# A change to a kernel

A Trainium2 kernel in raw Bass. Each change is traced through the code before it is run; then its result is given, and at the end why.

## The inputs

From the reference program:

~~~python
kernel_name = 'mk_vit_tower_d1_tok_img768_r4_075182'
~~~

The reference program's inputs, by name, type and shape:

~~~text
x: float32 [16, 3, 112, 112]
L0_tok_W_lin: float32 [192, 768]
L0_tok_b_lin: float32 [192]
L0_attn_Wqkv: float32 [576, 192]
L0_attn_Wp: float32 [192, 192]
L0_attn_bp: float32 [192]
L0_attn_w_q: float32 [12, 16]
L0_attn_w_k: float32 [12, 16]
L0_ffn_w_router: float32 [192, 8]
L0_ffn_wi: float32 [8, 192, 768]
L0_ffn_wo: float32 [8, 768, 192]
~~~

## The kernel

This version passes the check below. Parts that the changes do not touch are left out, as marked.

~~~python
from contextlib import ExitStack
import numpy as np
import concourse.bass as bass
from concourse import mybir
F32 = mybir.dt.float32
F32R = mybir.dt.float32r
BF16 = mybir.dt.bfloat16
ALU = mybir.AluOpType
ACT = mybir.ActivationFunctionType
AX = mybir.AxisListType
IMAGES, N_TOK, D = 16, 49, 192
PATCH = 768
KT = PATCH // 128
HEADS, HD = 12, 16
SCALE = float(HD) ** -0.5
EPS = 1e-5
E, F, CAP = 8, 768, 30
G, S = 8, 98
GH = G // 2
TH = GH * S
DA, DB = 128, 64
FT = F // 128
HS = GH * CAP
SLOTS = G * CAP
EC = E * CAP
NB = 12
B_COLS = 4 * N_TOK
A_COLS = 2 * B_COLS
QKV_J = DA + DB + DB + DB
QKV_W = 3 * QKV_J
SMALL = {}
def _place(name, width, at=[0]):
    SMALL[name] = (at[0], width)
    at[0] += width
_place("bias", D)
_place("ident", 128)
_place("eps", 2)
_place("power", 2)
# ... lines 39 to 41 left out
SMALL_FIRST = SMALL["wqk"][0] + SMALL["wqk"][1]
# ... lines 43 to 48 left out
_place("ones", S)
_place("rank", GH * E)
_place("iota", CAP)
SMALL_W = sum(w for _, w in SMALL.values())
WO = F
WEXP = WO + FT * D
def build(nc, x_in, wtok_in, wqkv_in, small_in, wexp_in, wexp_b_in, out):
    ctx = ExitStack()
    with ctx:
        def sb(name, shape, dt=F32, scope=ctx):
            return scope.enter_context(nc.sbuf_tensor(name, shape, dt))
        def sem(name):
            return ctx.enter_context(nc.semaphore(name))
        ps = ctx.enter_context(nc.psum_tensor("ps", [128, 8, 512], F32))
        small = sb("small", [128, SMALL_W])
        def const(name, rows=128):
            at, w = SMALL[name]
            return small[0:rows, at:at + w]
        filler = sb("filler", [128, 512], BF16)
        tri = sb("tri", [S, S], BF16)
        ones = sb("ones", [S, S], BF16)
        blk = sb("blk", [128, 4, 128])
        h = sb("h", [S, G, D])
        xn = sb("xn", [S, G, D])
        stats = sb("stats", [S, G, 6])
        moments = sb("moments", [S, G, 2])
        var = sb("var", [S, G])
        rstd = sb("rstd", [S, G])
        minus_mean = sb("minus_mean", [S, G])
        ln_bias = sb("ln_bias", [S, G])
        ACT_NORMS = (3, 4, 5)
        xn2t_a = sb("xn2t_a", [128, G, S])
        xn2t_b = sb("xn2t_b", [DB, G, S])
        x_lo = sb("x_lo", [S, G, D + DB], F32R)
        shifted = sb("shifted", [S, G, E])
        ex = sb("ex", [S, G, E])
        ex2 = sb("ex2", [S, G, E])
        ranked = sb("ranked", [S, G, E])
        ranked2 = sb("ranked2", [S, G, E])
        chosen = sb("chosen", [S, 2, 2, GH * E], BF16)
        slot2 = sb("slot2", [S, 2, 2, GH * E])
        slot = sb("slot", [S, 2, GH * E])
        gate = sb("gate", [S, 2, 3, GH * E])
        cols = sb("cols", [S, 2, 6, GH])
        disp = sb("disp", [S, G, EC], F32R)
        comb = sb("comb", [S, G, EC])
        comb7 = sb("comb7", [S, G, HS])
        ei = [sb(f"ei_{p}", [128, 2, E, SLOTS], F32R) for p in ("hi", "lo")]
        raw = sb("raw", [128, 2, WEXP])
        raw_b = sb("raw_b", [DB, 2, F])
        w = [sb(f"wexp{i}", [128, 2, WEXP], F32R) for i in range(2)]
        w_b = [sb(f"wexp_b{i}", [128, F], F32R) for i in range(2)]
        early = ExitStack()
        wqkv_hi = sb("wqkv_hi", [128, 2, QKV_W], F32R, early)
        wqkv_lo = sb("wqkv_lo", [128, 2, QKV_W], F32R, early)
        xnt_a = [sb(f"xnt_a_{p}", [128, G * S], F32R, early) for p in ("hi", "lo")]
        xnt_b = sb("xnt_b", [128, G * S], F32R, early)
        acol = sb("acol", [128, 2, 2, 5, NB], F32, early)
        def attention_tensors(half, names):
            return {n: sb(f"{n}{half}", [128, NB, N_TOK], F32, early) for n in names}
        att = [attention_tensors(0, "q"), attention_tensors(1, "")]
        unsplit = ExitStack()
        wqkv = sb("wqkv", [128, 2, QKV_W], F32, unsplit)
        unsplit.close()
        att[0].update(attention_tensors(0, "kvew"))
        embedding = ExitStack()
        x = sb("x", [128, 4, KT, 2 * S], F32, embedding)
        wtok = sb("wtok", [128, KT, D], F32, embedding)
        embedding.close()
        att[1].update(attention_tensors(1, "qkvew"))
        x_hi = sb("x_hi", [S, G, D + DB], F32R, early)
        early.close()
        h_hi = [sb(f"h_hi{i}", [128, FT, SLOTS], F32R) for i in range(2)]
        h_lo = [sb(f"h_lo{i}", [128, FT, SLOTS], F32R) for i in range(2)]
        y = sb("y", [HS, 2, 2, D])
        y_all = sb("y_all", [HS, 2, G, D])
        res = sb("res", [S, G, D])
        combT = sb("combT", [HS, G, 2, S])
        comb7T = sb("comb7T", [HS, G, S])
        y_low = sb("y_low", [HS, 2, D])
        x_loaded = [sem(f"x_loaded{c}") for c in range(5)]
        wtok_loaded = [sem(f"wtok_loaded{c}") for c in range(2)]
        filler_ready = sem("filler_ready")
        small_loaded = sem("small_loaded")
        wqkv_loaded = sem("wqkv_loaded")
        tables_loaded = sem("tables_loaded")
        qkv_hi = sem("qkv_hi")
        qkv_lo = sem("qkv_lo")
        biased = sem("biased")
        cast_ready = sem("cast_ready")
        blk_ready = sem("blk_ready")
        tok_ready = sem("tok_ready")
        added = sem("added")
# ... lines 142 to 166 left out
        tr2_ready = sem("tr2_ready")
        xn2t_ready = sem("xn2t_ready")
        router_ready = sem("router_ready")
        x_hi_ready = sem("x_hi_ready")
# ... lines 171 to 181 left out
        gate_step = sem("gate_step")
        comb_ready = sem("comb_ready")
        ei_hi_psum = sem("ei_hi_psum")
        ei_lo_psum = sem("ei_lo_psum")
        ei_hi_ready = sem("ei_hi_ready")
        ei_lo_ready = [sem(f"ei_lo_ready{i}") for i in range(2)]
        combT_psum = sem("combT_psum")
        combT_ready = sem("combT_ready")
        comb7_zero = sem("comb7_zero")
        comb7_ready = sem("comb7_ready")
        comb7T_psum = sem("comb7T_psum")
        comb7T_ready = sem("comb7T_ready")
        y_low_held = sem("y_low_held")
        wi_loaded = [sem(f"wi_loaded{i}") for i in range(2)]
        wo_loaded = [sem(f"wo_loaded{i}") for i in range(2)]
        wi_hi = sem("wi_hi")
        wi_lo = sem("wi_lo")
        wi_b_lo = sem("wi_b_lo")
        wo_hi = sem("wo_hi")
        wo_lo = sem("wo_lo")
        hid_psum = sem("hid_psum")
        hid_hi = sem("hid_hi")
        hid_lo = sem("hid_lo")
        y_psum = sem("y_psum")
        y_held = sem("y_held")
        y_moved = [sem(f"y_moved{i}") for i in range(2)]
        mix_psum = sem("mix_psum")
        res_ready = sem("res_ready")
        stored = sem("stored")
        block = ctx.enter_context(nc.Block())
        def blocks(bank):
            quads = ps[:, bank:bank + 2, :].rearrange("p b (h c) -> p (b h) c", h=2)[:, 0:NB // 4, 0:B_COLS]
            return quads.rearrange("p b (s n) -> p b s n", n=N_TOK)
        def a_blocks(bank):
            return ps[:, bank, :].rearrange("p (h c) -> p h c", h=2)[:, :, 0:B_COLS]
        def quads(t):
            return t.rearrange("p (b s) n -> p b s n", b=NB // 4)
        def spread(col):
            return col.rearrange("p (b s) -> p b s", b=NB // 4).unsqueeze(3).broadcast_to([128, NB // 4, 4, N_TOK])
        def normed(g, norm):
            p = norm * GH + g // 2
            by_act = [n in ACT_NORMS for n in range(p + 1)]
            return (xn_by_act, xn_by_dve)[not by_act[p]], 2 * (by_act.count(by_act[p]) - 1) + g % 2 + 1
        EMBED_BANK = 0
        TURN_BANK = 2
        PROJ_BANK = {"q": (4, 0), "k": (6, 6), "v": (4, 0)}
        LOGIT_BANK = ((2, 2), (6, 6))
        OUT_BANK = (4, 0)
        DISP_BANK = (4, 6, 2)
        Y_BANK = (6, 0)
        MIX_BANK = 2
        COMBT_BANK = (2, 6)
        COMB7T_BANK = 4
        def y_banks(e):
            bank = Y_BANK[e == E - 1]
            return ps[0:HS, bank:bank + 2, :]
        def dispatched(g, part):
            return ps[:, DISP_BANK[g % 3] + part, 0:2 * EC].rearrange("p (k e c) -> p k e c", k=2, e=E)
        def slots_of(t, g):
            return t[:, :, :, g * CAP:g * CAP + CAP]
        @block.sync
        def _(sp):
            half_k = KT // 2
            wtok_v = wtok_in.rearrange("p (k d) -> p k d", k=KT)
            x_v = x_in.rearrange("c p (k t) -> c p k t", k=KT)
            for k in (0, half_k):
                sp.dma_start(wtok[:, k:k + half_k, :], wtok_v[:, k:k + half_k, :]).then_inc(wtok_loaded[k // half_k], 16)
                sp.dma_start(x[:, 0, k:k + half_k], x_v[0, :, k:k + half_k]).then_inc(x_loaded[k // half_k], 16)
            sp.dma_start(small[:, 0:SMALL_FIRST], small_in[:, 0:SMALL_FIRST]).then_inc(small_loaded, 16)
            sp.dma_start(x[:, 1], x_v[1]).then_inc(x_loaded[2], 16)
            sp.dma_start(wqkv[:].rearrange("p k d -> p (k d)"), wqkv_in).then_inc(wqkv_loaded, 16)
            sp.dma_start(small[:, SMALL_FIRST:], small_in[:, SMALL_FIRST:]).then_inc(tables_loaded, 16)
            sp.dma_start(x[:, 2], x_v[2]).then_inc(x_loaded[3], 16)
            sp.dma_start(x[:, 3], x_v[3]).then_inc(x_loaded[4], 16)
            def load_in(e):
                sp.dma_start(raw[:, e % 2, 0:WO], wexp_in[e, :, 0:WO]).then_inc(wi_loaded[e % 2], 16)
                sp.dma_start(raw_b[:, e % 2, :], wexp_b_in[e]).then_inc(wi_loaded[e % 2], 16)
            def load_out(e):
                sp.dma_start(raw[:, e % 2, WO:WEXP], wexp_in[e, :, WO:WEXP]).then_inc(wo_loaded[e % 2], 16)
            def move_y(e):
                sp.wait_ge(y_held, e + 1)
                dst = y_all[CAP * (e % 4):CAP * (e % 4) + CAP, e // 4].rearrange("c (h g) d -> c h g d", h=2)
                for g in range(GH):
                    sp.dma_start(dst[:, :, g, :], y[g * CAP:g * CAP + CAP, e % 2]).then_inc(y_moved[e % 2], 16)
            for e in range(2):
                load_in(e)
                load_out(e)
            for e in range(2, E):
                sp.wait_ge(wi_hi, e - 1)
                sp.wait_ge(wi_lo, e - 1)
                sp.wait_ge(wi_b_lo, e - 1)
                load_in(e)
                sp.wait_ge(wo_hi, e - 1)
                sp.wait_ge(wo_lo, e - 1)
                load_out(e)
                if e >= 3:
                    move_y(e - 3)
            for e in range(E - 3, E - 1):
# ... lines 280 to 286 left out
        def _(pe):
            def mm(o, a, b, first, last):
                return nc.tensor.matmul(o, a, b, start=first, stop=last)
            def mm3(o, a, b, first, last):
                mm(o, a[0], b[0], first, False)
                mm(o, a[0], b[1], False, False)
                return mm(o, a[1], b[0], False, last)
            def embed(g):
                if g > 0 and g % 2 == 0:
                    pe.wait_ge(x_loaded[g // 2 + 1], 16)
                if g >= 2:
                    pe.wait_ge(added, g - 1)
                for k in range(KT):
                    if g == 0 and k % (KT // 2) == 0:
                        pe.wait_ge(wtok_loaded[k // (KT // 2)], 16)
                        pe.wait_ge(x_loaded[k // (KT // 2)], 16)
                    last = mm(ps[0:S, EMBED_BANK + g % 2, 0:D], x[:, g // 2, k, (g % 2) * S:(g % 2) * S + S],
                              wtok[:, k, :], k == 0, k == KT - 1)
                last.then_inc(tok_ready, 1)
            def transposed(g, done):
                b = TURN_BANK + g % 2
                nc.tensor.transpose(ps[0:DA, b, 0:S], xn[:, g, 0:DA], const("ident", S)[:, 0:S])
                nc.tensor.transpose(ps[0:DB, b, 128:128 + S], xn[:, g, DA:D], const("ident", S)[:, 0:S]).then_inc(done, 1)
            def turn(g):
                pe.wait_ge(*normed(g, 0))
                if g in (4, 5):
                    pe.wait_ge(att_shift[0], 1)
                elif g >= 2:
                    pe.wait_ge(xnt_lo_ready, g - 1)
                transposed(g, tr_ready)
            def project(j, half):
# ... lines 318 to 326 left out
                if half == 0:
                    pe.wait_ge(qkv_lo, 1 if j == "q" else 3)
                w0 = QKV_J * n
                t0 = TH * half
                def product(o, at, tokens, first, last):
                    hi, lo = (t[:, :, w0 + at:w0 + at + 128] for t in (wqkv_hi, wqkv_lo))
                    x_a, x_b = [t[:, tokens] for t in xnt_a], xnt_b[:, tokens]
                    mm3(o, (hi[:, 0, :], lo[:, 0, :]), x_a, first, False)
                    mm(o, hi[:, 1, :], x_b, False, False)
                    return mm(o, lo[:, 1, :], x_b, False, last)
                product(a_blocks(bank), 0, slice(t0, t0 + A_COLS), True, True)
                o = ps[:, bank + 1, 0:B_COLS]
                product(o, DA + DB, slice(t0, t0 + B_COLS), True, False)
                product(o, DA, slice(t0 + B_COLS, t0 + A_COLS), False, True).then_inc(proj_ready[j], 1)
            def logits(stage, half):
                bank = LOGIT_BANK[stage][half]
                if stage == 0:
# ... lines 344 to 346 left out
                    src = att[half]["q"]
                else:
                    pe.wait_ge(proj_held["k"], half + 1)
                    pe.wait_ge(kq_ready, half + 1)
# ... lines 351 to 353 left out
                mm(ps[:, bank + 1, 0:B_COLS], blk[:, 2 * stage + 1, :], src[:, A_COLS:], True,
                   True).then_inc(att_logits[stage], 1)
            def fill(n, bank=7):
                for _ in range(n):
                    mm(ps[:, bank, :], filler[:, 0:128], filler[:], True, True)
            def acc(o, a, b, first, last):
                return nc.tensor.matmul(o, a, b, start=first, stop=last, skip_group_check=True)
            def out_operands(t, g):
                t = t[:].rearrange("p s n -> p (s n)")
                r, c = DB * (g // 2), A_COLS + g % 2 * S
                return t[:, g * S:g * S + S], t[r:r + DB, c:c + S], r
            def residual_q(half):
                bank = OUT_BANK[half]
                pe.wait_ge(proj_held["v"], half + 1)
                for g in range(GH):
                    q_a, q_b, r = out_operands(att[half]["q"], g)
                    o = ps[0:S, bank + g // 2, g % 2 * D:g % 2 * D + D]
                    acc(o[:, 0:DA], q_a, const("ident"), g % 2 == 0, False)
                    acc(o[:, DA:D], q_b, const("ident")[r:r + DB, r:r + DB], False, False)
            def attention_out(half):
                bank = OUT_BANK[half]
                pe.wait_ge(u_ready, half + 1)
                for g in range(GH):
                    o = ps[0:S, bank + g // 2, g % 2 * D:g % 2 * D + D]
                    u_a, u_b, r = out_operands(att[half]["w"], g)
                    acc(o, u_a, const("wp_a"), False, False)
                    last = acc(o, u_b, const("wp_b")[r:r + DB, :], False, g % 2 == 1)
                    if g % 2 == 1:
                        last.then_inc(attn_out, 1)
            def turn2(g):
                pe.wait_ge(*normed(g, 1))
                if g < 2:
                    pe.wait_ge(att_shift[0], 2)
                else:
                    pe.wait_ge(xn2t_ready, g - 1)
                transposed(g, tr2_ready)
            def router(p):
                for gg in (2 * p, 2 * p + 1):
                    pe.wait_ge(xn2t_ready, gg + 1)
                    at = gg % GH * E
                    o = ps[0:S, OUT_BANK[p // 2], at:at + E]
                    mm(o, xn2t_a[:, gg, :], const("router_a"), True, False)
                    last = mm(o, xn2t_b[:, gg, :], const("router_b", DB), False, True)
                last.then_inc(router_ready, 1)
            def cumulate(half):
                bank = OUT_BANK[half] + 1
                pe.wait_ge(first_ready, half + 1)
                mm(ps[0:S, bank, 0:GH * E], tri[:], chosen[:, half, 0, :], True, True)
                mm(ps[0:S, bank, GH * E:2 * GH * E], ones[:], chosen[:, half, 0, :], True, False)
                pe.wait_ge(choice_ready, half + 1)
                mm(ps[0:S, bank, GH * E:2 * GH * E], tri[:], chosen[:, half, 1, :], False, True).then_inc(cum_ready, 1)
            def dispatch(g):
                pe.wait_ge(x_lo_ready, g // 2 + 1)
                pe.wait_ge(disp_ready, g // 2 + 1)
                if g == 0:
                    pe.wait_ge(cum_used, 1)
                elif g == 2:
                    pe.wait_ge(xn2t_ready, G)
                elif g >= 3:
                    pe.wait_ge(ei_hi_ready, g - 2)
                    pe.wait_ge(ei_lo_ready[(g - 3) // GH], (g - 3) % GH + 1)
                for i, (part, done) in enumerate(((x_hi, ei_hi_psum), (x_lo, ei_lo_psum))):
                    for c in range(2):
                        last = mm(ps[:, DISP_BANK[g % 3] + i, c * EC:c * EC + EC], part[:, g, c * 128:c * 128 + 128],
                                  disp[:, g, :], True, True)
                    last.then_inc(done, 1)
            def turn_comb(half):
                pe.wait_ge(comb_ready, half + 1)
                if half == 0:
                    pe.wait_ge(xn2t_ready, G)
                else:
                    pe.wait_ge(cum_used, 2)
                for q in range(4):
                    g = GH * half + q
                    b = COMBT_BANK[half] + q // 2
                    for s in range(2):
                        c = (q % 2 * 2 + s) * 128
                        rows = (HS, HS - CAP)[s]
                        last = nc.tensor.transpose(ps[0:rows, b, c:c + S], comb[:, g, s * HS:s * HS + rows],
                                                   const("ident", S)[:, 0:S])
                last.then_inc(combT_psum, 1)
            def turn_comb7():
                pe.wait_ge(comb7_ready, 2)
                for g in range(G):
                    last = nc.tensor.transpose(ps[0:HS, COMB7T_BANK + g // GH, g % GH * 128:g % GH * 128 + S],
                                               comb7[:, g, :], const("ident", S)[:, 0:S])
                last.then_inc(comb7T_psum, 1)
            def expert_in(e, pairs=range(FT // 2)):
                pe.wait_ge(wi_hi, e + 1)
                pe.wait_ge(wi_lo, e + 1)
                pe.wait_ge(wi_b_lo, e + 1)
                buf = e % 2
                for pair in pairs:
                    for t in range(2):
                        f = 2 * pair + t
                        o = ps[:, 3 * buf + pair, t * SLOTS:t * SLOTS + SLOTS]
                        mm3(o, [w[buf][:, p, f * 128:f * 128 + 128] for p in range(2)], [p[:, 0, e, :] for p in ei], True, False)
                        mm(o, w_b[buf][:, f * 128:f * 128 + 128], ei[0][:, 1, e, :], False, False)
                        last = mm(o, w_b[buf][:, f * 128:f * 128 + 128], ei[1][:, 1, e, :], False, True)
                    last.then_inc(hid_psum, 1)
            def expert_out(e, buf):
                pe.wait_ge(wo_hi, e + 1)
                pe.wait_ge(wo_lo, e + 1)
                pe.wait_ge(hid_hi, 3 * (e + 1))
                pe.wait_ge(hid_lo, 3 * (e + 1))
                for half in range(2):
                    bank = ps[0:HS, Y_BANK[e == E - 1] + half, 0:2 * D]
                    for f in range(FT):
                        cols = slice(half * HS, half * HS + HS)
                        wo = w[buf][:, :, WO + f * D:WO + f * D + D]
                        acc(bank.rearrange("p (h d) -> p h d", h=2), h_hi[buf][:, f, cols], wo, f == 0, False)
                        last = acc(bank[:, 0:D], h_lo[buf][:, f, cols], wo[:, 0, :], False, f == FT - 1)
                last.then_inc(y_psum, 1)
            def mixed(g):
                return ps[0:S, MIX_BANK + g // 2, g % 2 * 256:g % 2 * 256 + D]
            pe.wait_ge(filler_ready, 1)
            fill(11)
            embed(0)
            embed(1)
            embed(2)
            embed(3)
            pe.wait_ge(small_loaded, 16)
            turn(0)
            turn(1)
            embed(4)
            turn(2)
            turn(3)
            embed(5)
            project("q", 0)
            project("k", 0)
            logits(0, 0)
            embed(6)
# ... lines 486 to 492 left out
            residual_q(0)
            project("q", 1)
            project("k", 1)
            logits(0, 1)
            project("v", 1)
            pe.wait_ge(tables_loaded, 16)
            attention_out(0)
            residual_q(1)
            logits(1, 1)
            pe.wait_ge(att_shift[1], 2)
            fill(3)
            pe.wait_ge(att_exp[1], 2)
            fill(5)
            turn2(0)
            turn2(1)
            fill(2)
            attention_out(1)
            turn2(2)
            turn2(3)
            router(0)
            router(1)
            fill(4)
            turn2(4)
            turn2(5)
            fill(1)
            router(2)
            fill(2)
            turn2(6)
            turn2(7)
            fill(1)
            router(3)
            pe.wait_ge(cast_ready, 2)
            cumulate(0)
            fill(3, 7)
            dispatch(0)
            pe.wait_ge(route_shift, 2)
            fill(1, 0)
            dispatch(1)
            fill(4, 0)
            cumulate(1)
            fill(2, 0)
            dispatch(2)
            fill(1, 0)
            dispatch(3)
            dispatch(4)
            dispatch(5)
            fill(1, 0)
            dispatch(6)
            fill(1, 0)
            dispatch(7)
            pe.wait_ge(ei_hi_ready, G)
            pe.wait_ge(ei_lo_ready[0], GH)
            pe.wait_ge(ei_lo_ready[1], GH)
            turn_comb(0)
            expert_in(0, (0,))
            turn_comb7()
            expert_in(0, (1,))
            turn_comb(1)
            pe.wait_ge(combT_ready, 1)
            expert_in(0, (2,))
            for e in range(E - 1):
                if e == 0:
                    pe.wait_ge(comb7T_ready, 1)
                else:
                    pe.wait_ge(hid_lo, 3 * e)
                expert_in(e + 1)
                if e == 0:
                    pe.wait_ge(combT_ready, 2)
                else:
                    pe.wait_ge(y_held, e)
                expert_out(e, e % 2)
            pe.wait_ge(hid_lo, 3 * E)
            pe.wait_ge(y_moved[0], 16 * GH * 2)
            pe.wait_ge(y_moved[1], 16 * GH * 2)
            for g in range(G):
                acc(mixed(g), combT[:, g, 0, :], y_all[:, 0, g, :], g % 2 == 0, False)
            expert_out(E - 1, (E - 1) % 2)
            pe.wait_ge(y_moved[0], 16 * GH * 4)
            pe.wait_ge(y_moved[1], 16 * GH * 3)
            n = HS - CAP
            for g in range(G):
                acc(mixed(g), combT[0:n, g, 1, :], y_all[0:n, 1, g, :], False, False)
            pe.wait_ge(y_held, E)
            for g in range(G):
                last = acc(mixed(g), comb7T[:, g, :], y[:, (E - 1) % 2, g // GH, :], False, g % 2 == 1)
                if g % 2 == 1:
                    last.then_inc(mix_psum, 1)
        @block.scalar
        def _(act):
            def copy_turned(g, ready, to_a, to_b, bank, done, count):
                act.wait_ge(ready, count)
                nc.scalar.activation(to_a, ps[0:DA, bank, 0:S], ACT.Copy)
                nc.scalar.activation(to_b, ps[0:DB, bank, 128:128 + S], ACT.Copy).then_inc(done, 1)
            def hold(j, half):
                bank = PROJ_BANK[j][half]
                act.wait_ge(proj_ready[j], half + 1)
                nc.scalar.activation(quads(att[half][j][:]), blocks(bank), ACT.Copy).then_inc(proj_held[j], 1)
            def att_exps(stage, half):
                act.wait_ge(att_shift[stage], half + 1)
                e = att[half]["e"]
                nc.scalar.activation(e[:], e[:], ACT.Exp).then_inc(att_exp[stage], 1)
            def turned1(g):
                bank, cols = TURN_BANK + g % 2, slice(g * S, g * S + S)
                act.wait_ge(tr_ready, g + 1)
                nc.scalar.activation(xnt_a[0][:, cols], ps[0:DA, bank, 0:S], ACT.Copy)
                nc.scalar.activation(xnt_b[0:DB, cols], ps[0:DB, bank, 128:128 + S], ACT.Copy).then_inc(xnt_hi_ready, 1)
            def split_qkv(j):
                cols = slice(QKV_J * j, QKV_J * j + QKV_J)
                nc.scalar.activation(wqkv_hi[:, :, cols], wqkv[:, :, cols], ACT.Copy).then_inc(qkv_hi, 1)
            def turned2(g):
                copy_turned(g, tr2_ready, xn2t_a[:, g, :], xn2t_b[:, g, :], TURN_BANK + g % 2, xn2t_ready, g + 1)
            def norm_apply(p):
                act.wait_ge(ln_bias_ready, p - ACT_NORMS[0] + 1)
                for i in range(2):
                    g = 2 * (p % GH) + i
                    nc.scalar.activation(xn[:, g, :], h[:, g, :], ACT.Identity, bias=ln_bias[:, g:g + 1],
                                         scale=rstd[:, g:g + 1]).then_inc(xn_by_act, 1)
            def split_x(p):
                act.wait_ge(*normed(2 * p + 1, 1))
                gs = slice(2 * p, 2 * p + 2)
                nc.scalar.activation(x_hi[:, gs, 0:D], xn[:, gs, :], ACT.Copy)
                nc.scalar.activation(x_hi[:, gs, D:], xn[:, gs, DA:], ACT.Copy).then_inc(x_hi_ready, 1)
            def route_exps(half):
                act.wait_ge(route_shift, half + 1)
                gs = slice(GH * half, GH * half + GH)
                nc.scalar.activation(ex[:, gs, :], shifted[:, gs, :], ACT.Exp).then_inc(route_exp, 1)
            def slots_hi(g):
                act.wait_ge(ei_hi_psum, g + 1)
                nc.scalar.activation(slots_of(ei[0], g), dispatched(g, 0), ACT.Copy).then_inc(ei_hi_ready, 1)
            def slots_lo(g):
                act.wait_ge(ei_lo_psum, g + 1)
                nc.scalar.activation(slots_of(ei[1], g), dispatched(g, 1), ACT.Copy).then_inc(ei_lo_ready[0], 1)
            def split_in(e):
                act.wait_ge(wi_loaded[e % 2], 2 * 16 * (e // 2 + 1))
                if e >= 2:
                    act.wait_ge(hid_psum, 3 * (e - 1))
                nc.scalar.activation(w_b[e % 2][0:DB, :], raw_b[:, e % 2, :], ACT.Copy)
                nc.scalar.activation(w[e % 2][:, 0, 0:WO], raw[:, e % 2, 0:WO], ACT.Copy).then_inc(wi_hi, 1)
            def split_out(e):
                act.wait_ge(wo_loaded[e % 2], 16 * (e // 2 + 1))
                if e >= 2:
                    act.wait_ge(y_psum, e - 1)
                nc.scalar.activation(w[e % 2][:, 0, WO:WEXP], raw[:, e % 2, WO:WEXP], ACT.Copy).then_inc(wo_hi, 1)
            def hidden_hi(e, pairs=range(FT // 2)):
                for pair in pairs:
                    act.wait_ge(hid_psum, 3 * e + pair + 1)
                    if e >= 2 and pair == 0:
                        act.wait_ge(y_psum, e - 1)
                    nc.scalar.activation(h_hi[e % 2][:, 2 * pair:2 * pair + 2, :],
                                         ps[:, 3 * (e % 2) + pair, 0:2 * SLOTS].rearrange("p (t s) -> p t s", t=2),
                                         ACT.Relu).then_inc(hid_hi, 1)
            def turned_comb(half):
                act.wait_ge(combT_psum, half + 1)
                for s in range(2):
                    rows = (HS, HS - CAP)[s]
                    src = ps[0:rows, COMBT_BANK[half]:COMBT_BANK[half] + 2, :]
                    src = src.rearrange("p b (g e s) -> p b g e s", g=2, e=2)[:, :, :, s, 0:S]
                    dst = combT[0:rows, GH * half:GH * half + GH, s, :].rearrange("p (b g) s -> p b g s", b=2)
                    last = nc.scalar.activation(dst, src, ACT.Copy)
                last.then_inc(combT_ready, 1)
            def turned_comb7():
                act.wait_ge(comb7T_psum, 1)
                src = ps[0:HS, COMB7T_BANK:COMB7T_BANK + 2, :].rearrange("p b (g s) -> p b g s", g=GH)[:, :, :, 0:S]
                nc.scalar.activation(comb7T[:].rearrange("p (b g) s -> p b g s", b=2), src, ACT.Copy)\
                    .then_inc(comb7T_ready, 1)
            def low_y(e):
                act.wait_ge(y_psum, e + 1)
                if e >= 1:
                    act.wait_ge(y_held, e)
                nc.scalar.activation(y_low[:], y_banks(e)[:, :, D:2 * D], ACT.Copy).then_inc(y_low_held, 1)
# ... lines 663 to 720 left out
        def _(dve):
            def norm_stats(p):
                g0 = 2 * (p % GH)
                for i in range(2):
                    (embedded, attended)[p // GH](g0 + i)
                for i in range(2):
                    dve.wait_ge(added, 2 * p + i + 1)
                    nc.vector.bn_stats(stats[:, g0 + i, :], h[:, g0 + i, :]).then_inc(ln_stats, 1)
                for i in range(2):
                    dve.wait_ge(ln_stats, 2 * p + i + 1)
                    nc.vector.bn_aggr(moments[:, g0 + i, :], stats[:, g0 + i, :]).then_inc(ln_moments, 1)
            def norm_apply(p):
                dve.wait_ge(ln_rstd, p + 1)
                for i in range(2):
                    g = 2 * (p % GH) + i
                    nc.vector.tensor_scalar(xn[:, g, :], h[:, g, :], moments[:, g, 0:1], rstd[:, g:g + 1],
                                            ALU.subtract, ALU.mult).then_inc(xn_by_dve, 1)
            def turned1(g):
                bank, cols = TURN_BANK + g % 2, slice(g * S, g * S + S)
                dve.wait_ge(xnt_hi_ready, g + 1)
                nc.vector.tensor_tensor(xnt_a[1][:, cols], ps[0:DA, bank, 0:S], xnt_a[0][:, cols].bitcast(F32), ALU.subtract)
                nc.vector.tensor_tensor(xnt_b[DB:128, cols], ps[0:DB, bank, 128:128 + S], xnt_b[0:DB, cols].bitcast(F32),
                                        ALU.subtract).then_inc(xnt_lo_ready, 1)
            def embedded(g):
                dve.wait_ge(tok_ready, g + 1)
                nc.vector.tensor_tensor(h[:, g, :], ps[0:S, EMBED_BANK + g % 2, 0:D], const("bias", S), ALU.add).then_inc(added, 1)
            def attended(g):
                dve.wait_ge(attn_out, g // 2 + 1)
                dve.wait_ge(biased, g // 2 + 1)
                bank = OUT_BANK[g // GH] + g % GH // 2
                nc.vector.tensor_tensor(h[:, g, :], ps[0:S, bank, g % 2 * D:g % 2 * D + D], h[:, g, :],
                                        ALU.add).then_inc(added, 1)
            def col(half, stage, n):
                return acol[:, half, stage, n, :]
            def softmax_shift(stage, half):
                lg, e = blocks(LOGIT_BANK[stage][half]), att[half]["e"]
                dve.wait_ge(att_logits[stage], half + 1)
                nc.vector.tensor_reduce(col(half, stage, 0).rearrange("p (b s) -> p b s", b=NB // 4), lg, AX.X,
                                        ALU.max).then_inc(att_max[stage], 1)
                dve.wait_ge(att_max[stage], half + 1)
                if stage == 1:
                    dve.wait_ge(att_weighted[0], half + 1)
                nc.vector.tensor_tensor(quads(e[:]), lg, spread(col(half, stage, 0)), ALU.subtract)\
                    .then_inc(att_shift[stage], 1)
            def softmax_sum(stage, half):
                dve.wait_ge(att_exp[stage], half + 1)
                nc.vector.tensor_reduce(col(half, stage, 1), att[half]["e"][:], AX.X, ALU.add).then_inc(att_sum[stage], 1)
                dve.wait_ge(att_sum[stage], half + 1)
                nc.vector.reciprocal(col(half, stage, 3), col(half, stage, 1)).then_inc(att_rsum[stage], 1)
            def softmax_mean(stage, half):
                dve.wait_ge(att_weighted[stage], half + 1)
                nc.vector.tensor_reduce(col(half, stage, 2), att[half]["w"][:], AX.X, ALU.add).then_inc(att_wsum[stage], 1)
                dve.wait_ge(att_wsum[stage], half + 1)
                dve.wait_ge(att_rsum[stage], half + 1)
                nc.vector.tensor_tensor(col(half, stage, 4), col(half, stage, 2), col(half, stage, 3), ALU.mult)\
                    .then_inc(att_glob[stage], 1)
                dve.wait_ge(att_glob[stage], half + 1)
                src, done = (("k", kq_ready), ("v", u_ready))[stage]
                dve.wait_ge(proj_held[src], half + 1)
                nc.vector.tensor_tensor(quads(att[half]["w"][:]), quads(att[half][src][:]),
                                        spread(col(half, stage, 4)), ALU.mult).then_inc(done, 1)
            steps = [0]
            def step(ins):
                steps[0] += 1
                ins.then_inc(route_step, 1)
                dve.wait_ge(route_step, steps[0])
            def per_group(c):
                return c.unsqueeze(2).broadcast_to([S, GH, E])
            def route_shifts(half):
                gs = slice(GH * half, GH * half + GH)
                lg = ps[0:S, OUT_BANK[half], 0:GH * E].rearrange("p (g e) -> p g e", g=GH)
                dve.wait_ge(router_ready, 2 * (half + 1))
                step(nc.vector.tensor_reduce(cols[:, half, 0, :], lg, AX.X, ALU.max))
                nc.vector.tensor_tensor(shifted[:, gs, :], lg, per_group(cols[:, half, 0, :]), ALU.subtract)\
                    .then_inc(route_shift, 1)
            def flat(t):
                return t.rearrange("p g e -> p (g e)")
            def route_first(half):
                gs = slice(GH * half, GH * half + GH)
                rank = const("rank", S)
                rank3 = rank.rearrange("p (g e) -> p g e", g=GH)
                first = chosen[:, half, 0, :].rearrange("p (g e) -> p g e", g=GH)
                dve.wait_ge(route_exp, half + 1)
                step(nc.vector.scalar_tensor_tensor(flat(ranked[:, gs, :]), flat(ex[:, gs, :]), 1.0, rank, ALU.is_ge, ALU.mult))
                step(nc.vector.tensor_reduce(cols[:, half, 3, :], ranked[:, gs, :], AX.X, ALU.max))
                nc.vector.tensor_tensor(first, rank3, per_group(cols[:, half, 3, :]), ALU.is_equal).then_inc(first_ready, 1)
                nc.vector.tensor_reduce(cols[:, half, 1, :], ex[:, gs, :], AX.X, ALU.add)
            def route_second(half):
                gs = slice(GH * half, GH * half + GH)
                rank3 = const("rank", S).rearrange("p (g e) -> p g e", g=GH)
                second = chosen[:, half, 1, :].rearrange("p (g e) -> p g e", g=GH)
                dve.wait_ge(first_ready, half + 1)
                step(nc.vector.scalar_tensor_tensor(flat(ex2[:, gs, :]), chosen[:, half, 0, :], -2.0, flat(ex[:, gs, :]),
                                                    ALU.mult, ALU.add))
                step(nc.vector.tensor_reduce(cols[:, half, 4, :], ex2[:, gs, :], AX.X, ALU.max))
                step(nc.vector.tensor_tensor(ranked2[:, gs, :], ex2[:, gs, :], per_group(cols[:, half, 4, :]), ALU.is_equal))
                step(nc.vector.tensor_tensor(ranked[:, gs, :], ranked2[:, gs, :], rank3, ALU.mult))
                step(nc.vector.tensor_reduce(cols[:, half, 5, :], ranked[:, gs, :], AX.X, ALU.max))
                nc.vector.tensor_tensor(second, rank3, per_group(cols[:, half, 5, :]), ALU.is_equal).then_inc(choice_ready, 1)
                nc.vector.reciprocal(cols[:, half, 2, :], cols[:, half, 1, :]).then_inc(rsum_ready, 1)
            def route_slots(half):
# ... lines 822 to 824 left out
                nc.vector.tensor_tensor(slot2[:, half].rearrange("p c n -> p (c n)"), chosen[:, half].rearrange("p c n -> p (c n)"),
                                        cum, ALU.mult).then_inc(cum_used, 1)
                dve.wait_ge(cum_used, half + 1)
                nc.vector.tensor_tensor(slot[:, half, :], slot2[:, half, 0, :], slot2[:, half, 1, :], ALU.add).then_inc(slot_ready, 1)
                dve.wait_ge(slot_ready, half + 1)
                for p in range(2):
                    g0 = GH * half + 2 * p
                    n = 2 * E
                    nc.vector.tensor_tensor(
                        disp[:, g0:g0 + 2, :].rearrange("p g (e c) -> p (g e) c", e=E),
                        slot[:, half, p * n:p * n + n].unsqueeze(2).broadcast_to([S, n, CAP]),
                        const("iota", S).unsqueeze(1).broadcast_to([S, n, CAP]), ALU.is_equal).then_inc(disp_ready, 1)
            def slots_lo(g):
                dve.wait_ge(ei_lo_psum, g + 1)
                nc.vector.tensor_copy(slots_of(ei[1], g), dispatched(g, 1)).then_inc(ei_lo_ready[1], 1)
            def hidden_lo(e):
                for pair in range(FT // 2):
                    dve.wait_ge(hid_hi, 3 * e + pair + 1)
                    if e >= 2 and pair == 0:
                        dve.wait_ge(y_psum, e - 1)
                    nc.vector.scalar_tensor_tensor(
                        h_lo[e % 2][:, 2 * pair:2 * pair + 2, :].rearrange("p t s -> p (t s)"),
                        ps[:, 3 * (e % 2) + pair, 0:2 * SLOTS], 0.0,
                        h_hi[e % 2][:, 2 * pair:2 * pair + 2, :].rearrange("p t s -> p (t s)").bitcast(F32),
                        ALU.max, ALU.subtract).then_inc(hid_lo, 1)
            def split_in_b(e):
                dve.wait_ge(wi_hi, e + 1)
                nc.vector.tensor_tensor(w_b[e % 2][DB:128, :], raw_b[:, e % 2, :], w_b[e % 2][0:DB, :].bitcast(F32),
                                        ALU.subtract).then_inc(wi_b_lo, 1)
            def hold_y(e):
                dve.wait_ge(y_low_held, e + 1)
                if e >= 2:
                    dve.wait_ge(y_moved[e % 2], 16 * GH * (e // 2))
                nc.vector.tensor_tensor(y[:, e % 2], y_banks(e)[:, :, 0:D], y_low[:], ALU.add).then_inc(y_held, 1)
            nc.vector.memset(filler[:], 1.0).then_inc(filler_ready, 1)
            dve.wait_ge(small_loaded, 16)
            at = SMALL["wqk"][0]
            for j in range(4):
                nc.vector.tensor_scalar(blk[:, j, :], const("mask"), small[:, at + j:at + j + 1], SCALE, ALU.mult,
                                        ALU.mult).then_inc(blk_ready, 1)
            norm_stats(0)
            norm_apply(0)
# ... lines 867 to 894 left out
            dve.wait_ge(tables_loaded, 16)
            nc.vector.tensor_copy(tri[:], const("tri", S)).then_inc(cast_ready, 1)
            nc.vector.tensor_copy(ones[:], const("ones", S)).then_inc(cast_ready, 1)
            norm_stats(6)
            norm_stats(7)
# ... lines 900 to 919 left out
            for p in range(4):
                dve.wait_ge(mix_psum, p + 1)
                nc.vector.tensor_tensor(res[:, 2 * p:2 * p + 2, :],
                                        ps[0:S, MIX_BANK + p, :].rearrange("p (g d) -> p g d", g=2)[:, :, 0:D],
                                        h[:, 2 * p:2 * p + 2, :], ALU.add).then_inc(res_ready, 1)
        @block.gpsimd
        def _(pool):
            def inverse_std(p):
                gs = slice(2 * (p % GH), 2 * (p % GH) + 2)
                pool.wait_ge(ln_moments, 2 * p + 2)
                nc.gpsimd.tensor_tensor(var[:, gs], moments[:, gs, 1], const("eps", S), ALU.add).then_inc(ln_var, 1)
                if p in ACT_NORMS:
                    nc.gpsimd.tensor_tensor(minus_mean[:, gs], moments[:, gs, 0], const("minus", S), ALU.mult).then_inc(ln_minus, 1)
                pool.wait_ge(ln_var, p + 1)
                nc.gpsimd.tensor_tensor(rstd[:, gs], var[:, gs], const("power", S), ALU.pow).then_inc(ln_rstd, 1)
                if p in ACT_NORMS:
                    pool.wait_ge(ln_minus, p - ACT_NORMS[0] + 1)
                    pool.wait_ge(ln_rstd, p + 1)
                    nc.gpsimd.tensor_tensor(ln_bias[:, gs], minus_mean[:, gs], rstd[:, gs], ALU.mult).then_inc(ln_bias_ready, 1)
            def weigh(stage, half):
                pool.wait_ge(att_exp[stage], half + 1)
                src = "qk"[stage]
                pool.wait_ge(proj_held[src], half + 1)
                if stage == 1:
                    pool.wait_ge(att_logits[1], half + 1)
                nc.gpsimd.tensor_tensor(att[half]["w"][:], att[half]["e"][:], att[half][src][:], ALU.mult)\
                    .then_inc(att_weighted[stage], 1)
            def split_qkv(j):
                cols = slice(QKV_J * j, QKV_J * j + QKV_J)
                pool.wait_ge(qkv_hi, j + 1)
                nc.gpsimd.tensor_tensor(wqkv_lo[:, :, cols], wqkv[:, :, cols], wqkv_hi[:, :, cols].bitcast(F32),
                                        ALU.subtract).then_inc(qkv_lo, 1)
            def bias(p):
                pool.wait_ge(*normed(2 * p + 1, 0))
                gs = slice(2 * p, 2 * p + 2)
                nc.gpsimd.tensor_tensor(h[:, gs, :], h[:, gs, :], const("bp", S).unsqueeze(1).broadcast_to([S, 2, D]),
                                        ALU.add).then_inc(biased, 1)
            def split(e, hi, done, a, b):
                pool.wait_ge(hi, e + 1)
                nc.gpsimd.tensor_tensor(w[e % 2][:, 1, a:b], raw[:, e % 2, a:b], w[e % 2][:, 0, a:b].bitcast(F32),
                                        ALU.subtract).then_inc(done, 1)
            def split_in(e):
                split(e, wi_hi, wi_lo, 0, WO)
            def split_out(e):
                split(e, wo_hi, wo_lo, WO, WEXP)
            def split_x(p):
                pool.wait_ge(x_hi_ready, p + 1)
                gs = slice(2 * p, 2 * p + 2)
                nc.gpsimd.tensor_tensor(x_lo[:, gs, 0:D], xn[:, gs, :], x_hi[:, gs, 0:D].bitcast(F32), ALU.subtract)
                nc.gpsimd.tensor_tensor(x_lo[:, gs, D:], xn[:, gs, DA:], x_hi[:, gs, D:].bitcast(F32), ALU.subtract)\
                    .then_inc(x_lo_ready, 1)
            def gates(half):
                gs = slice(GH * half, GH * half + GH)
                n = GH * E
                pool.wait_ge(rsum_ready, half + 1)
                pool.wait_ge(choice_ready, half + 1)
                nc.gpsimd.tensor_tensor(gate[:, half, 0, :], chosen[:, half, 0, :], chosen[:, half, 1, :], ALU.add)\
                    .then_inc(gate_step, 1)
                nc.gpsimd.tensor_tensor(gate[:, half, 1, :].rearrange("p (g e) -> p g e", g=GH), ex[:, gs, :],
                                        cols[:, half, 2, :].unsqueeze(2).broadcast_to([S, GH, E]), ALU.mult)\
                    .then_inc(gate_step, 1)
                pool.wait_ge(gate_step, 3 * half + 2)
                nc.gpsimd.tensor_tensor(gate[:, half, 2, :], gate[:, half, 0, :], gate[:, half, 1, :], ALU.mult)\
                    .then_inc(gate_step, 1)
                pool.wait_ge(gate_step, 3 * half + 3)
                pool.wait_ge(disp_ready, 2 * half + 2)
                nc.gpsimd.tensor_tensor(comb[:, gs, :].rearrange("p g (e c) -> p (g e) c", e=E),
                                        disp[:, gs, :].rearrange("p g (e c) -> p (g e) c", e=E).bitcast(F32),
                                        gate[:, half, 2, :].unsqueeze(2).broadcast_to([S, n, CAP]), ALU.mult)\
                    .then_inc(comb_ready, 1)
                pool.wait_ge(comb_ready, half + 1)
                own = comb7[:, gs, :].rearrange("p g n -> p (g n)")
                for g in range(GH):
                    at = g * (HS + CAP)
                    last = nc.gpsimd.tensor_copy(own[:, at:at + CAP], comb[:, GH * half + g, EC - CAP:EC])
                last.then_inc(comb7_ready, 1)
            nc.gpsimd.memset(comb7[:], 0.0).then_inc(comb7_zero, 1)
            pool.wait_ge(comb7_zero, 1)
            pool.wait_ge(small_loaded, 16)
            inverse_std(0)
            split_qkv(0)
            inverse_std(1)
            split_qkv(1)
            split_qkv(2)
            inverse_std(2)
            pool.wait_ge(tables_loaded, 16)
            bias(0)
            bias(1)
            weigh(0, 0)
            inverse_std(3)
            bias(2)
            weigh(1, 0)
            bias(3)
            split_in(0)
            weigh(0, 1)
            split_out(0)
            inverse_std(4)
            weigh(1, 1)
            inverse_std(5)
            split_x(0)
            inverse_std(6)
            inverse_std(7)
            split_x(1)
            split_in(1)
            split_x(2)
            split_x(3)
            gates(0)
            gates(1)
            for e in range(E - 1):
                if e + 2 < E:
                    split_in(e + 2)
                split_out(e + 1)
def kernel(**inputs):
    import concourse.bacc as _bacc
    from concourse.bass_utils import run_bass_kernel_spmd as _run
    a = {k: np.asarray(v) for k, v in inputs.items()}
    f32 = np.float32
    xi = a["x"].reshape(IMAGES, 3, 7, 16, 7, 16).transpose(3, 5, 1, 0, 2, 4).reshape(KT, 128, 4, 2 * S)
    xi = np.ascontiguousarray(xi.transpose(2, 1, 0, 3)).reshape(4, 128, KT * 2 * S)
    wt = np.ascontiguousarray(a["L0_tok_W_lin"].T.reshape(KT, 128, D).transpose(1, 0, 2)).reshape(128, KT * D)
    wq = a["L0_attn_Wqkv"].T
    wqkv = np.zeros((128, 2, QKV_W), f32)
    for k, rows in enumerate((slice(0, DA), slice(DA, D))):
        n = rows.stop - rows.start
        for j in range(3):
            at = QKV_J * j
            wqkv[:n, k, at:at + DA] = wq[rows, D * j:D * j + DA]
            wqkv[:n, k, at + DA + DB:at + DA + 2 * DB] = wq[rows, D * j + DA:D * j + D]
    wqkv[DB:, 1] = wqkv[:DB, 1]
    small = np.zeros((128, SMALL_W), f32)
    def put(name, value):
        at, w = SMALL[name]
        value = np.asarray(value)
        small[:value.shape[0], at:at + w] = value
    put("bias", np.broadcast_to(a["L0_tok_b_lin"], (128, D)))
    head = np.arange(128) // HD
    put("bp", np.broadcast_to(a["L0_attn_bp"], (128, D)))
    put("mask", (head[:, None] == head[None, :]).astype(f32))
    wqv, wkv = a["L0_attn_w_q"].reshape(D), a["L0_attn_w_k"].reshape(D)
    put("wqk", np.stack([wqv[:DA], np.tile(wqv[DA:], 2), wkv[:DA], np.tile(wkv[DA:], 2)], axis=1))
    put("ident", np.eye(128, dtype=f32))
    wp = a["L0_attn_Wp"].T
    put("wp_a", wp[:DA])
# ... lines 1063 to 1067 left out
    put("rank", np.broadcast_to(np.tile(E - np.arange(E, dtype=f32), GH), (S, GH * E)))
    put("iota", np.broadcast_to(np.arange(1, CAP + 1, dtype=f32), (S, CAP)))
    put("eps", np.full((S, 2), EPS, f32))
    put("power", np.full((S, 2), -0.5, f32))
# ... lines 1072 to 1080 left out
    args = [nc.dram_tensor(k, v.shape, F32, kind="ExternalInput").ap() for k, v in arrays.items()]
    out = nc.dram_tensor("out_0_dram", (IMAGES * N_TOK, D), F32, kind="ExternalOutput").ap()
# ... lines 1083 to 1086 left out
~~~

## The check

Each version is built for the chip and then run in the instruction-level simulator with its race detector on. The run must end, and the outputs must be finite and agree with the reference within bounds. A version can fail by a data race, a semaphore race, a deadlock, NaN or inf, wrong values, a read of memory that it has not written, or a refusal by the build. The simulator fills memory that was never written with NaN and refuses most reads of bytes that still belong to an earlier tile.

## Change 1, to the kernel above

~~~diff
--- before.py
+++ after.py
@@ -92,7 +92,7 @@
         cols = sb("cols", [S, 2, 6, GH])
         disp = sb("disp", [S, G, EC], F32R)
         comb = sb("comb", [S, G, EC])
-        comb7 = sb("comb7", [S, G, HS])
+        comb7 = sb("comb7", [S, 2, GH * (HS + CAP)])
         ei = [sb(f"ei_{p}", [128, 2, E, SLOTS], F32R) for p in ("hi", "lo")]
         raw = sb("raw", [128, 2, WEXP])
         raw_b = sb("raw_b", [DB, 2, F])
@@ -230,7 +230,7 @@
         DISP_BANK = (4, 6, 2)
         Y_BANK = (6, 0)
         MIX_BANK = 2
-        COMBT_BANK = (2, 6)
+        COMBT_BANK = (0, 6)
         COMB7T_BANK = 4
         def y_banks(e):
             bank = Y_BANK[e == E - 1]
@@ -420,8 +420,6 @@
             def turn_comb(half):
                 pe.wait_ge(comb_ready, half + 1)
                 if half == 0:
-                    pe.wait_ge(xn2t_ready, G)
-                else:
                     pe.wait_ge(cum_used, 2)
                 for q in range(4):
                     g = GH * half + q
@@ -436,7 +434,7 @@
                 pe.wait_ge(comb7_ready, 2)
                 for g in range(G):
                     last = nc.tensor.transpose(ps[0:HS, COMB7T_BANK + g // GH, g % GH * 128:g % GH * 128 + S],
-                                               comb7[:, g, :], const("ident", S)[:, 0:S])
+                                               comb7[:, g // GH, g % GH * HS:g % GH * HS + HS], const("ident", S)[:, 0:S])
                 last.then_inc(comb7T_psum, 1)
             def expert_in(e, pairs=range(FT // 2)):
                 pe.wait_ge(wi_hi, e + 1)
@@ -536,19 +534,17 @@
             dispatch(3)
             dispatch(4)
             dispatch(5)
-            fill(1, 0)
+            turn_comb(0)
             dispatch(6)
-            fill(1, 0)
             dispatch(7)
             pe.wait_ge(ei_hi_ready, G)
             pe.wait_ge(ei_lo_ready[0], GH)
             pe.wait_ge(ei_lo_ready[1], GH)
-            turn_comb(0)
+            pe.wait_ge(combT_ready, 1)
             expert_in(0, (0,))
             turn_comb7()
             expert_in(0, (1,))
             turn_comb(1)
-            pe.wait_ge(combT_ready, 1)
             expert_in(0, (2,))
             for e in range(E - 1):
                 if e == 0:
@@ -987,12 +983,10 @@
                                         disp[:, gs, :].rearrange("p g (e c) -> p (g e) c", e=E).bitcast(F32),
                                         gate[:, half, 2, :].unsqueeze(2).broadcast_to([S, n, CAP]), ALU.mult)\
                     .then_inc(comb_ready, 1)
-                pool.wait_ge(comb_ready, half + 1)
-                own = comb7[:, gs, :].rearrange("p g n -> p (g n)")
-                for g in range(GH):
-                    at = g * (HS + CAP)
-                    last = nc.gpsimd.tensor_copy(own[:, at:at + CAP], comb[:, GH * half + g, EC - CAP:EC])
-                last.then_inc(comb7_ready, 1)
+                own = comb7[:, half, :].rearrange("p (g n) -> p g n", g=GH)[:, :, 0:CAP]
+                last_gate = gate[:, half, 2, :].rearrange("p (g e) -> p g e", g=GH)[:, :, E - 1:E]
+                nc.gpsimd.tensor_tensor(own, disp[:, gs, EC - CAP:EC].bitcast(F32), last_gate.broadcast_to([S, GH, CAP]),
+                                        ALU.mult).then_inc(comb7_ready, 1)
             nc.gpsimd.memset(comb7[:], 0.0).then_inc(comb7_zero, 1)
             pool.wait_ge(comb7_zero, 1)
             pool.wait_ge(small_loaded, 16)
~~~

### Trace

1. The hunks in order.
 - `comb7`: `[S, G, HS]` becomes `[S, 2, GH * (HS + CAP)]`, that is `[98, 2, 600]`.
 - `COMBT_BANK` goes from `(2, 6)` to `(0, 6)`: half 0's transposes move to banks 0 and 1.
 - `turn_comb`: the `xn2t_ready` wait goes; `cum_used, 2` moves from half 1 to half 0.
 - `turn_comb7` indexes `comb7[:, g // GH, g % GH * HS ...]`.
 - PE program: two `fill(1, 0)` go, `turn_comb(0)` moves between `dispatch(5)` and `dispatch(6)`, and `wait_ge(combT_ready, 1)` moves ahead of `expert_in(0, (0,))`.
 - `gates`: the wait on `comb_ready` and four copies become one multiply from `disp` and `gate` into `comb7`.

2. Space. `comb7` grows from 3840 to 4800 bytes per partition.
 - Up to `w_b`, with `SMALL_W` about 1308 words (part of its table is left out, so widths are taken from use): small 5232, filler/tri/ones/blk 3464, h and xn 12288, statistics 384, xn2t 6272, x_lo 8192, five routing tensors 1280, chosen/slot2/slot/gate/cols 1984, disp and comb 15360, comb7 4800, ei 30720, raw 15360, raw_b 6144, w 30720, w_b 6144. Sum 148344.
 - Early stack: wqkv_hi/lo 15360, xnt 9408, acol 960, q0 2352, att[0] rest 9408, then x and wtok 23424: 60912. The later set (h_hi 11520, h_lo 11520, y 3072, y_all 12288, res 6144, combT 6272, comb7T 3136, y_low 1536) is 55488, smaller.
 - Peak is about 209256 against about 208 KiB, the usable figure the Trainium skill gives under "SBUF — State Buffer". About 3.5 KB is left. Everything after `comb7` shifts equally, so overlays keep their relative places.

3. Layout of `comb7`. Writer: `"p (g n) -> p g n", g=4` gives n = 150, columns 0:30. g=0 writes 0..29, g=1 150..179, g=3 450..479. Reader: group g takes 120g..120g+119. Group 1 sees its data at offset 30, group 3 (360..479) at offset 90..119. The old code wrote `at = g * (HS + CAP)`, the same positions in a 480-wide half. Columns 480..599 are never read. `memset(comb7[:])` covers all 1200 words, and `pool.wait_ge(comb7_zero, 1)` orders it. The layout is exact.

4. The new multiply. `disp[:, gs, 210:240]` is `[98, 4, 30]`; `last_gate` is `[98, 4, 1]`, broadcast to `[98, 4, 30]`. `comb` for e = 7 was disp times that same gate, so values are equal. All operands are SBUF, legal for GpSimd, and `disp` is read through `.bitcast(F32)` as in the neighbour. Sources: `gate_step >= 3*half+3` covers `gate[:, half, 2]`, and `disp_ready >= 2*half+2` covers both pairs of `disp`. The removed `comb_ready` wait protected only the read of `comb`, which no longer happens. `comb7_ready` still reaches 2, one increment per half, as `turn_comb7` awaits.

5. Are banks 0 and 1 free at the early `turn_comb(0)`? Bank 0 held router logits of half 1; `pe.wait_ge(route_shift, 2)` after `dispatch(0)` covers DVE's reads. Later bank 0 writes are PE fills, on the same engine, and matmuls complete in program order according to the Trainium skill's "TensorE" page. Bank 1 held `cumulate(1)`; its reader, the multiply in `route_slots`, increments `cum_used`, and half 0 now waits for 2. Part of `route_slots` is left out, but the printed increment sits on the reading instruction. The attention sums there were consumed before `route_shift` 2 on DVE. Free.

6. Dropped waits. Half 0 no longer uses banks 2 and 3, so `xn2t_ready` is not needed there; `dispatch(2)` still waits for G before bank 2. Half 1 uses banks 6 and 7: cumulation is in banks 5 and 1, and PE has already passed `cum_used, 2`. The last users of 6 and 7, dispatch 7, are closed by `ei_hi_ready, G` and the two `ei_lo_ready` waits, still before `turn_comb(1)`.

7. Does anything overwrite banks 0/1 before ACT copies them? Dispatch 6 writes 4/5, dispatch 7 writes 6/7. `expert_in(0, (0,))` writes bank 0 and pair 1 bank 1; both now follow `pe.wait_ge(combT_ready, 1)`. Pair 2 writes bank 2, last used by dispatch 5, whose readers are closed by the ei waits. `expert_in(1)` writes 3, 4, 5: bank 3 is also closed by the ei waits, 4/5 by `comb7T_ready`. Start flags on `expert_in` reset the bits per output group; the first group in each bank is finished when the second starts.

8. Can PE's earlier wait for `comb_ready, 1` deadlock? Pool reaches `gates(0)` after `split_x(3)`, which needs `x_hi_ready` 4 from ACT. ACT's program is left out. But `dispatch(6)` waits for `x_lo_ready` 4, and the original ran, so nothing ahead of ACT's `split_x(3)` can need dispatch 6. Pool's `split_in(1)` precedes `split_x(2)`, already needed by `dispatch(4)`. DVE side: `cum_used` 2 and `disp_ready` 2 come before `disp_ready` 3, which dispatch 4 needed; `rsum_ready` 1 follows `choice_ready` 1 inside `route_second(0)`, before half 1's choice. No cycle there.

9. `combT` overlays early memory. Within the region, `x_hi` is at about 49248..57439 (28080 + 9408 + 11760), `combT` at 44544..50815. They overlap, in groups 0 and 1 of `x_hi`; dispatch 6 and 7 now follow `turn_comb(0)`, but read groups 6 and 7 of `x_hi`, outside `combT`. Could ACT's `turned_comb(0)` write too soon? In the passing version PE waited for `ei_hi_ready, G` before `turn_comb(0)`, so ACT's `turned_comb(0)` had to stand after `slots_hi(7)`, otherwise that version would hang. ACT is unchanged, and `act.wait_ge(ei_hi_psum, g + 1)` with g = 7 means all `x_hi` reads are done. The overlap is ordered.

10. Can the moved `combT_ready, 1` wait hang? ACT must reach `turned_comb(0)` without needing `hid_psum` 1 or 2, or `comb7T_psum`, since PE now produces those later. The old version proves only that it does not need `hid_psum` 3. The order of `turned_comb(0)` and `hidden_hi(0, (0,))` is in left-out lines. If `hidden_hi` stood first, it would be a cycle; PE's old issue order, with `turn_comb(0)` ahead of pair 0, gives no sign of that. The printed lines show no cycle. The slots copies before it need only dispatches 6 and 7, which PE issues before the wait.

11. Neighbours of the new position: `dispatch(6)` waits for `ei_hi_ready` 4 and `ei_lo_ready[0]` 4, `ei_lo_ready[1]` per its index; these come from dispatches up to 3, unaffected by the turn. Removing the fills takes away no data or increment.

12. Weighing. Layout, operands, banks and space close. The riskiest overlap is ACT's write of `combT` over `x_hi`; it is closed by `slots_hi(7)`'s wait on `ei_hi_psum`. The residual doubt is ACT's unseen order against the moved `combT_ready` wait, a possible hang that nothing printed supports. The forecast is a pass.

Verdict before the run: it passes the check (chance of passing: 85 in 100).

### Result

The version passed the check.

## Why change 1 passed

A near version failed with a data race:

~~~text
PsumBankConflict: PSUM bank conflict (core 0): PE WRITE(ps) and the earlier DVE READ(ps) both use PSUM bank 3, partitions 0-31, and nothing orders them: the earlier instruction is DVE instruction #146 and engine PE is only synchronized with DVE instructions through #145.
Prior Instruction I-1703 : DVE TensorCopy wait:S[ei_lo_psum]>=6 out=[dt.float32r@ei_lo_set+150:[[3840, 128], [240, 16], [1, 30]]] in=[dt.float32@ps_set+1536:[[4096, 128], [1, 480]]]  update:S[ei_lo_ready1]++1
[cut]
~~~

From that version to this one:

~~~diff
--- before.py
+++ after.py
@@ -538,5 +538,4 @@
             dispatch(6)
             dispatch(7)
-            fill(1, 3)
             pe.wait_ge(ei_hi_ready, G)
             pe.wait_ge(ei_lo_ready[0], GH)
~~~

The tightest place is the end of the dispatches. `dispatch(5)` uses `DISP_BANK[2]`, banks 2 and 3, and DVE's `slots_lo(5)` reads bank 3.

`dispatch(7)` waits for `ei_lo_ready[1]` only up to 1, which is `slots_lo(4)`. After it PE is therefore not yet ordered behind `slots_lo(5)`. The near version put `fill(1, 3)` exactly there, before `pe.wait_ge(ei_lo_ready[1], GH)`.

The message fits: the earlier read is a DVE TensorCopy, waiting for `ei_lo_psum` 6 and writing at `ei_lo_set+150`, group 5. It is instruction #146, and PE is synchronized only through #145.

This version has no such fill. Its next bank 3 write is in `expert_in(1)`, after the wait for `GH`.

The moved transposes hold in the same way. Banks 0 and 1 are free after `route_shift` 2 and `cum_used` 2. They are copied out before `expert_in(0, (0,))` because of `pe.wait_ge(combT_ready, 1)`.

The rule comes from the message and the Trainium skill's "PSUM — Partial Sum Buffer": two engines on one bank and quadrant must be ordered by a wait.

On a chip. No chip run of this version is shown, and a pass in the simulator leaves that open.

The trace in hindsight. The forecast was right. Steps 5 to 7 decided it: they tie each reused bank to a wait, bank 3 included ("bank 3 is also closed by the ei waits"), which is the place the near version broke.

Step 11 is false where it says `dispatch(6)` waits for "`ei_lo_ready[1]` per its index": (6-3)//4 is 0, so it tests only `ei_lo_ready[0]` for 4; `dispatch(7)` is the first to test `ei_lo_ready[1]`, for 1.

Steps 8 and 10 rested on ACT's left-out program, and step 9 inferred its order soundly from the passing version. The pass settles, for the simulator, that the moved `combT_ready` wait closes no cycle.

To carry over. When a PE filler or transpose is moved among rotating PSUM banks, find the last reader of that bank and the highest semaphore value PE has already waited for; a wait placed after the write orders nothing.
